# Rebalancing of the first GCN layer: dense against gathered blocks, hi/lo gathers that take in the per-ten overflow row, and placement of the counting buffers

A Trainium2 kernel in Tile, reviewed for correctness before it was run.

## The reference

~~~python
import numpy as np
import jax
import jax.numpy as jnp
def _softmax(x, axis=-1):
    return jax.nn.softmax(x, axis=axis)
def _gelu(x):
    return jax.nn.gelu(x, approximate=True)
def _silu(x):
    return jax.nn.silu(x)
def _sigmoid(x):
    return jax.nn.sigmoid(x)
def _layernorm(x, axis=-1, eps=1e-05):
    m = jnp.mean(x, axis=axis, keepdims=True)
    v = jnp.var(x, axis=axis, keepdims=True)
    return (x - m) / jnp.sqrt(v + eps)
def _scatter_add(tgt, idx, src, axis=0):
    return tgt.at[idx].add(src)
def _segment_sum(src, seg, n):
    return jax.ops.segment_sum(src, seg, n)
kernel_name = 'mk_gnn_resnorm_d1_gnn_r16_9d0d69'
def setup_inputs(seed: int=0):
    np.random.seed(seed)
    _w = jnp.asarray
    def _rec_inputs():
        import jax
        import jax.numpy as jnp
        _gk = jax.random.key(seed)
        x = -0.0003713 + 1 * jax.random.normal(jax.random.fold_in(_gk, 1), (6250, 256), jnp.float32)
        src = jax.random.randint(jax.random.fold_in(_gk, 2), (100000,), 0, 6250, jnp.int32)
        dst = jax.random.randint(jax.random.fold_in(_gk, 3), (100000,), 0, 6250, jnp.int32)
        _o = jnp.argsort(dst, stable=True)
        src = src[_o]
        dst = dst[_o]
        return (x, src, dst)
    x, src, dst = _rec_inputs()
    def _L0_gnn_setup():
        import jax, jax.numpy as jnp
        import numpy as np
        N_NODES = 3125
        def _gcn_layer(h_in, W, b, src, dst, norm_edge, n_nodes):
            h = h_in @ W
            msg = h[src] * norm_edge[:, None]
            agg = jax.ops.segment_sum(msg, dst, num_segments=n_nodes)
            return agg + b
        key = jax.random.key(seed)
        ks = jax.random.split(key, 8)
        n, c_in, c_out = (N_NODES, 256, 256)
        hid = 2 * c_out
        E = 50000
        x = jax.random.normal(ks[0], (n, c_in), dtype=jnp.float32)
        edge_index = jax.random.randint(ks[1], (2, E), 0, n, dtype=jnp.int64)
        def glorot(k, fan_in, fan_out):
            s = jnp.sqrt(6.0 / (fan_in + fan_out)).astype(jnp.float32)
            return jax.random.uniform(k, (fan_in, fan_out), jnp.float32, -s, s)
        return {'x': x, 'edge_index': edge_index, 'W1': glorot(ks[2], c_in, hid), 'b1': jnp.zeros((hid,), jnp.float32), 'W2': glorot(ks[3], hid, hid), 'b2': jnp.zeros((hid,), jnp.float32), 'W3': glorot(ks[4], hid, c_out), 'b3': jnp.zeros((c_out,), jnp.float32)}
    _L0_gnn_all = _L0_gnn_setup()
    _L0_gnn_in = {k: v for k, v in _L0_gnn_all.items() if k in ('W1', 'b1', 'W2', 'b2', 'W3', 'b3')}
    del _L0_gnn_all
    return {'x': x, 'src': src, 'dst': dst, 'L0_gnn_W1': _L0_gnn_in['W1'], 'L0_gnn_b1': _L0_gnn_in['b1'], 'L0_gnn_W2': _L0_gnn_in['W2'], 'L0_gnn_b2': _L0_gnn_in['b2'], 'L0_gnn_W3': _L0_gnn_in['W3'], 'L0_gnn_b3': _L0_gnn_in['b3']}
def reference(x, src, dst, L0_gnn_W1, L0_gnn_b1, L0_gnn_W2, L0_gnn_b2, L0_gnn_W3, L0_gnn_b3):
    import jax
    import jax.numpy as jnp
    def _L0_gnn_ref(x, edge_index, W1, b1, W2, b2, W3, b3):
        import jax, jax.numpy as jnp
        import numpy as np
        N_NODES = 3125
        def _gcn_layer(h_in, W, b, src, dst, norm_edge, n_nodes):
            h = h_in @ W
            msg = h[src] * norm_edge[:, None]
            agg = jax.ops.segment_sum(msg, dst, num_segments=n_nodes)
            return agg + b
        n = x.shape[0]
        loops = jnp.arange(n, dtype=edge_index.dtype)
        src = jnp.concatenate([edge_index[0], loops])
        dst = jnp.concatenate([edge_index[1], loops])
        deg = jax.ops.segment_sum(jnp.ones_like(dst, dtype=x.dtype), dst, num_segments=n)
        dinv = jnp.where(deg > 0, jax.lax.rsqrt(deg), 0.0)
        norm_edge = dinv[src] * dinv[dst]
        h = x
        for W, b in ((W1, b1), (W2, b2), (W3, b3)):
            h = jax.nn.relu(_gcn_layer(h, W, b, src, dst, norm_edge, n))
        return h
    edge_index = jnp.stack([src, dst])
    x = _layernorm(x + _L0_gnn_ref(x, edge_index, L0_gnn_W1, L0_gnn_b1, L0_gnn_W2, L0_gnn_b2, L0_gnn_W3, L0_gnn_b3), axis=-1)
    return x
_drawn_inputs = setup_inputs
def setup_inputs(seed=0):
    import zlib
    import numpy as np
    out = dict(_drawn_inputs(seed))
    spreads = {'L0_gnn_b1': (0.0, 0.267), 'L0_gnn_b2': (0.0, 0.1), 'L0_gnn_b3': (0.0, 0.1)}
    factors = {'L0_gnn_W1': 8.0}
    for name, (base, spread) in spreads.items():
        noise = np.random.default_rng([zlib.crc32(name.encode()), seed]).standard_normal(out[name].shape)
        drawn = base * np.exp(spread * noise) if base else spread * noise
        out[name] = jnp.asarray(drawn.astype(out[name].dtype))
    for name, factor in factors.items():
        out[name] = (out[name] * factor).astype(out[name].dtype)
    return out
~~~

## The kernel before

This version passed the check below.

Parts that the change does not touch are left out, as marked.

~~~python
from collections import deque
from contextlib import ExitStack
import concourse.bass as bass
import concourse.tile as tile
from concourse import mybir
from concourse.bass import ds
from concourse.masks import make_identity
from concourse._compat import with_exitstack
F32 = mybir.dt.float32
F32R = mybir.dt.float32r
BF16 = mybir.dt.bfloat16
I32 = mybir.dt.int32
U8 = mybir.dt.uint8
AF = mybir.ActivationFunctionType
ALU = mybir.AluOpType
DVE = mybir.EngineType.DVE
SP = mybir.EngineType.SP
POOL = mybir.EngineType.Pool
ACT = mybir.EngineType.Activation
P = 128
EPS = 1e-5
Q = 125
KF = 16
CAP = KF * P
GRP = 10
SOON = 2
LATE = 6
HOTS = 4
PIECE = 5
SPLIT = ((0, 0, 5), (1, 2, 8), (3, 4, 9))
SPLIT_ROWS = (10, 7, 11)
LOANED = 4
RETURN = 6
SHORT = 6
COPIED = 3
ALONE_COPIED = 3
SPARE = 1
COUNTING = 3
FEW = 24
BOTH_FROM = (28, 50, 50)
BOTH_LAG = 5
TEAM = 3
TEAMS = 4
HOME = 19
MANY = 29
ALONE = 2
G = 5
GB = Q // G
WIDE = 5
EVEN = Q // 16 * 16
def by_rows(queue, tile_rows, dram_rows, store=False):
    for s in (slice(0, EVEN), slice(EVEN, Q)):
        if store:
            queue.dma_start(out=dram_rows[s], in_=tile_rows[s])
        else:
            queue.dma_start(out=tile_rows[s], in_=dram_rows[s])
@with_exitstack
def general_path(ctx: ExitStack, tc: tile.TileContext, x, flat, wts, load_w3, room, out):
    nc = tc.nc
    w1_sb, w2_sb, w3_sb, b1, b2_sb, b3 = wts
    N, C = x.shape
    HID = w1_sb.shape[2]
    EC = flat.shape[1]
    E = flat.shape[0] * EC
    NB = (N + P - 1) // P
    NPAD = NB * P
    NBIN = NB + 1
    LAST = N - (NB - 1) * P
    NCH = (E + NB * (P - 1)) // P
    NST = NCH + 2
    KC = C // P
    KH = HID // P
    const = ctx.enter_context(tc.tile_pool(name="const", bufs=1))
    dram = ctx.enter_context(tc.tile_pool(name="dram", bufs=1, space=bass.MemoryType.DRAM))
    table0 = dram.tile([NPAD, C], F32, name="table0")
    table1 = dram.tile([NPAD, HID], F32, name="table1")
    table2 = dram.tile([NPAD, C], F32, name="table2")
    binned = dram.tile([P * NST, 1], I32, name="binned")
    b1_sb = const.tile([P, HID], F32, name="b1_sb")
    nc.scalar.dma_start(out=b1_sb, in_=bass.AP(tensor=b1.tensor, offset=b1.offset, ap=[[0, P], [1, HID]]))
    b3_sb = const.tile([P, C], F32, name="b3_sb")
    nc.scalar.dma_start(out=b3_sb, in_=bass.AP(tensor=b3.tensor, offset=b3.offset, ap=[[0, P], [1, C]]))
    agg = const.tile([P, NB, HID], F32, name="agg")
    dinv = const.tile([P, NB], F32, name="dinv")
    ident = const.tile([P, P], F32, name="ident")
    make_identity(nc, ident)
    cols_i = const.tile([P, P], I32, name="cols_i")
    nc.gpsimd.iota(cols_i, pattern=[[1, P]], base=0, channel_multiplier=0)
    cols = const.tile([P, P], F32, name="cols")
    nc.vector.tensor_copy(cols, cols_i)
    ones = const.tile([P, P], F32, name="ones")
    nc.vector.memset(ones, 1.0)
    sidx = const.tile([P, NST], I32, name="sidx")
    dlo = const.tile([P, NST], F32, name="dlo")
    blk_of = const.tile([1, NST], I32, name="blk_of")
    with tc.tile_pool(name="edges", bufs=1) as ep, \
            tc.tile_pool(name="scan", bufs=1) as sp, \
            tc.tile_pool(name="xin", bufs=4) as xp, \
            tc.tile_pool(name="ps_small", bufs=1, space=bass.MemoryType.PSUM) as pss:
        both = room[:, :2 * EC].bitcast(I32).rearrange("p (c t) -> p c t", t=2)
        nc.sync.dma_start(out=both, in_=flat)
        src_i = ep.tile([P, EC], I32, name="src_i", tag="e1")
        nc.vector.tensor_copy(src_i, both[:, :, 0])
        dst_i = ep.tile([P, EC], I32, name="dst_i", tag="e0")
        nc.vector.tensor_copy(dst_i, both[:, :, 1])
        pad = ep.tile([P, NST], I32, name="pad", tag="g0")
        nc.gpsimd.memset(pad, N * 256 + P)
        nc.sync.dma_start(out=binned.rearrange("(p g) o -> p (g o)", p=P), in_=pad)
        upper = ep.tile([P, P], F32, name="upper")
        part_i = ep.tile([P, 1], I32, name="part_i")
        nc.gpsimd.iota(part_i, pattern=[[0, 1]], base=0, channel_multiplier=1)
        part = ep.tile([P, 1], F32, name="part")
        nc.vector.tensor_copy(part, part_i)
        nc.vector.tensor_scalar(upper, cols, part, None, op0=ALU.is_gt)
        upper_eq = ep.tile([P, P], F32, name="upper_eq")
        nc.vector.tensor_scalar(upper_eq, cols, part, None, op0=ALU.is_ge)
        blk_i = ep.tile([P, EC], I32, name="blk_i", tag="e2")
# ... lines 118 to 124 left out
        cnt = ep.tile([P, NBIN], F32, name="cnt")
        for b in range(NBIN):
            eq = sp.tile([P, EC], BF16, name="eq")
            nc.vector.tensor_scalar(eq, blk, float(b), None, op0=ALU.is_equal, op1=ALU.add,
                                    accum_out=cnt[:, b:b + 1])
        tot_ps = pss.tile([P, NBIN], F32, name="tot_ps")
        nc.tensor.matmul(tot_ps, lhsT=ones, rhs=cnt, start=True, stop=True)
        tot_i = ep.tile([P, NBIN], I32, name="tot_i")
        nc.vector.tensor_scalar(tot_i, tot_ps, float(P - 1), None, op0=ALU.add)
        nch_i = ep.tile([P, NBIN], I32, name="nch_i")
        nc.vector.tensor_single_scalar(nch_i, tot_i, 7, op=ALU.logical_shift_right)
        nch = ep.tile([P, NBIN], F32, name="nch")
        nc.vector.tensor_copy(nch, nch_i)
        end = ep.tile([P, NBIN], F32, name="end")
        nc.vector.tensor_tensor_scan(end, ones[:, :NBIN], nch, 0.0, op0=ALU.mult, op1=ALU.add)
        first = ep.tile([P, NBIN], F32, name="first")
        nc.vector.tensor_sub(first, end, nch)
        before_ps = pss.tile([P, NBIN], F32, name="before_ps")
        nc.tensor.matmul(before_ps, lhsT=upper, rhs=cnt, start=True, stop=True)
        base = ep.tile([P, NBIN], F32, name="base")
        nc.vector.tensor_scalar(base, first, float(P), -1.0, op0=ALU.mult, op1=ALU.add)
        off = ep.tile([P, NBIN], F32, name="off")
# ... lines 147 to 149 left out
        for b in range(NBIN):
            mask = sp.tile([P, EC], I32, name="mask")
            nc.vector.tensor_scalar(mask, blk, float(b), None, op0=ALU.is_equal)
            rank = sp.tile([P, EC], F32, name="rank")
            nc.vector.tensor_tensor_scan(rank, ones[:, 0:1].to_broadcast([P, EC]), mask, off[:, b:b + 1], op0=ALU.mult, op1=ALU.add)
            nc.vector.copy_predicated(pos, mask, rank)
        pos_i = ep.tile([P, EC], I32, name="pos_i", tag="e0")
        nc.vector.tensor_copy(pos_i, pos)
        chunk_i = ep.tile([P, EC], I32, name="chunk_i", tag="e1")
        nc.vector.tensor_single_scalar(chunk_i, pos_i, 7, op=ALU.logical_shift_right)
        row_i = ep.tile([P, EC], I32, name="row_i", tag="e2")
# ... lines 161 to 169 left out
        totc_ps = pss.tile([NB, 1], F32, name="totc_ps")
        nc.tensor.matmul(totc_ps, lhsT=cnt[:, :NB], rhs=ones[:, 0:1], start=True, stop=True)
        totc_i = ep.tile([NB, 1], I32, name="totc_i")
        nc.vector.tensor_scalar(totc_i, totc_ps, float(P - 1), None, op0=ALU.add)
        nchc_i = ep.tile([NB, 1], I32, name="nchc_i")
        nc.vector.tensor_single_scalar(nchc_i, totc_i, 7, op=ALU.logical_shift_right)
        nchc = ep.tile([NB, 1], F32, name="nchc")
        nc.vector.tensor_copy(nchc, nchc_i)
        endc_ps = pss.tile([NB, 1], F32, name="endc_ps")
        nc.tensor.matmul(endc_ps, lhsT=upper_eq[:NB, :NB], rhs=nchc, start=True, stop=True)
        endc = ep.tile([NB, 1], F32, name="endc")
        nc.vector.tensor_copy(endc, endc_ps)
        chunk_no = ep.tile([NB, NST], I32, name="chunk_no", tag="g1")
        nc.gpsimd.iota(chunk_no, pattern=[[1, NST]], base=0, channel_multiplier=0)
        ended = ep.tile([NB, NST], F32, name="ended")
        nc.vector.tensor_scalar(ended, chunk_no, endc, None, op0=ALU.is_ge)
        for c0 in range(0, NST, 512):
            c1 = min(NST, c0 + 512)
            bo_ps = pss.tile([1, 512], F32, name="bo_ps")
            nc.tensor.matmul(bo_ps[:, :c1 - c0], lhsT=ones[:NB, 0:1], rhs=ended[:, c0:c1], start=True, stop=True)
            nc.vector.tensor_scalar(blk_of[:, c0:c1], bo_ps[:, :c1 - c0], float(NB - 1), None, op0=ALU.min)
        J = max(j for j in range(1, 25) if EC % j == 0)
        cols_b = ep.tile([P, P], BF16, name="cols_b")
        nc.vector.tensor_copy(cols_b, cols)
        lo_b = ep.tile([P, EC], BF16, name="lo_b")
        nc.vector.tensor_copy(lo_b, lo_i)
        blk_b = ep.tile([P, EC], BF16, name="blk_b")
        nc.vector.tensor_copy(blk_b, blk)
        deg_ps = pss.tile([P, NB], F32, name="deg_ps")
# ... lines 199 to 210 left out
        deg = ep.tile([P, NB], F32, name="deg")
        nc.vector.tensor_scalar(deg, deg_ps, 1.0, None, op0=ALU.add)
        root = ep.tile([P, NB], F32, name="root")
        nc.scalar.activation(root, deg, AF.Sqrt)
        nc.vector.reciprocal(dinv, root)
        real = ep.tile([P, 1], F32, name="real")
        nc.vector.tensor_scalar(real, part, float(LAST), None, op0=ALU.is_lt)
        nc.vector.tensor_mul(dinv[:, NB - 1:NB], dinv[:, NB - 1:NB], real)
        for b in range(NB):
            n = min(P, N - b * P)
            x_t = xp.tile([P, C], F32, name="x_t")
# ... lines 222 to 226 left out
        got = ep.tile([P, NST], I32, name="got", tag="g0")
        nc.sync.dma_start(out=got, in_=binned.rearrange("(p g) o -> p (g o)", p=P))
        nc.vector.tensor_single_scalar(sidx, got, 8, op=ALU.logical_shift_right)
        got_lo = ep.tile([P, NST], I32, name="got_lo", tag="g1")
# ... lines 231 to 233 left out
    onehot = ctx.enter_context(tc.tile_pool(name="onehot", bufs=6))
    work = ctx.enter_context(tc.tile_pool(name="work", bufs=2))
    small = ctx.enter_context(tc.tile_pool(name="small", bufs=4))
    ps_acc = ctx.enter_context(tc.tile_pool(name="ps_acc", bufs=4, space=bass.MemoryType.PSUM))
    ps_tr = ctx.enter_context(tc.tile_pool(name="ps_tr", bufs=2, space=bass.MemoryType.PSUM))
    ps_mm = ctx.enter_context(tc.tile_pool(name="ps_mm", bufs=2, space=bass.MemoryType.PSUM))
    AHEAD = 3
    def aggregate(table, width):
        accs = {}
        def sums(g):
# ... lines 244 to 247 left out
            hot = onehot.tile([P, P], F32, name="hot")
            nc.vector.tensor_scalar(hot, cols, dlo[:, g:g + 1], None, op0=ALU.is_equal)
            acc = ps_acc.tile([P, HID], F32, name="acc")
# ... lines 251 to 262 left out
    def transposed(b, width):
        k_n = width // P
        z = work.tile([P, HID], F32, name="z")
        nc.scalar.activation(z[:, :width], agg[:, b, :width], AF.Copy, scale=dinv[:, b:b + 1])
        zt_ps = ps_tr.tile([P, KH, P], F32, name="zt_ps")
        for k in range(k_n):
            nc.tensor.transpose(zt_ps[:, k, :], z[:, k * P:(k + 1) * P], ident)
        zt = work.tile([P, KH, P], F32, name="zt")
# ... lines 271 to 273 left out
    for b in range(NB):
        zt = transposed(b, C)
        y_ps = ps_mm.tile([P, HID], F32, name="mm")
        for k in range(KC):
            nc.tensor.matmul(y_ps, lhsT=zt[:, k, :], rhs=w1_sb[:, k, :], start=(k == 0), stop=(k == KC - 1))
        y = work.tile([P, HID], F32, name="y")
# ... lines 280 to 284 left out
    for b in range(NB):
        zt = transposed(b, HID)
        ht_ps = ps_mm.tile([P, KH, P], F32, name="mm")
# ... lines 288 to 291 left out
        ht = work.tile([P, KH, P], F32, name="ht")
        for f in range(KH):
            nc.scalar.activation(ht[:, f, :], ht_ps[:, f, :], AF.Relu, bias=b2_sb[:, f:f + 1])
        u_ps = ps_mm.tile([P, HID], F32, name="mm")
# ... lines 296 to 300 left out
    eps = const.tile([P, 1], F32, name="eps")
    nc.vector.memset(eps, EPS)
    for b in range(NB):
        n = min(P, N - b * P)
        xr = work.tile([P, C], F32, name="xr")
        nc.sync.dma_start(out=xr[:n], in_=x[b * P:b * P + n, :])
        y = work.tile([P, HID], F32, name="y")
        nc.vector.scalar_tensor_tensor(y[:n, :C], agg[:n, b, :C], dinv[:n, b:b + 1], b3_sb[:n],
                                       op0=ALU.mult, op1=ALU.add)
        r = work.tile([P, C], F32, name="r")
        nc.vector.scalar_tensor_tensor(r[:n], y[:n, :C], 0.0, xr[:n], op0=ALU.max, op1=ALU.add)
        stats = small.tile([P, nc.vector.BN_STATS_DIM], F32, name="stats")
        nc.vector.bn_stats(stats[:n], r[:n])
        mv = small.tile([P, nc.vector.BN_AGGR_DIM], F32, name="mv")
        nc.vector.bn_aggr(mv[:n], stats[:n])
        sd = small.tile([P, 1], F32, name="sd")
        nc.scalar.activation(sd[:n], mv[:n, 1:2], AF.Sqrt, bias=eps[:n])
        rs = small.tile([P, 1], F32, name="rs")
        nc.vector.reciprocal(rs[:n], sd[:n])
        o = work.tile([P, C], F32, name="o")
        nc.vector.tensor_scalar(o[:n], r[:n], mv[:n, 0:1], rs[:n], op0=ALU.subtract, op1=ALU.mult)
        nc.scalar.dma_start(out=out[b * P:b * P + n, :], in_=o[:n])
def rows_of(room, g):
    at = g // 10 * 2560 % room.shape[1]
    return room[:Q, at:at + 2560].rearrange("p (b c) -> p b c", b=10)
@with_exitstack
def sorted_path(ctx: ExitStack, tc: tile.TileContext, x, edges, starts, found, wts, biases, room, late, out):
# ... lines 328 to 332 left out
    N, C = x.shape
    HID = w1_sb.shape[2]
    EC = d.shape[1]
    NB = N // Q
    KC = C // P
    KH = HID // P
    NG = NB // GRP
    CUTS = NB // PIECE
    const = ctx.enter_context(tc.tile_pool(name="sconst", bufs=1))
    dram = ctx.enter_context(tc.tile_pool(name="sdram", bufs=1, space=bass.MemoryType.DRAM))
    tables = [dram.tile([N + 1, w], F32, name=f"tab{i}") for i, w in enumerate((C, HID, C))]
    both_halves = [dram.tile([N + 1, 2 * C], F32, name=f"both{n}") for n in range(2)]
    kept = dram.tile([MANY, Q, NB * Q], U8, name="kept")
    all_parts = const.tile([P, NB, 2 * C], F32R, name="parts")
    parts = all_parts[:Q]
    src = const.tile([P, NB, KF], I32, name="ssrc")
    dlo = const.tile([P, NB, KF + 1], F32, name="sdlo")
    rest = const.tile([P, NG, 2], I32, name="rest")
    dinv = const.tile([Q, NB], F32, name="sdinv")
    NW = -(-MANY * GB // Q)
    slots = const.tile([P, NW, 2, Q], BF16, name="slots")
    ps_mat = ctx.enter_context(tc.tile_pool(name="sps_mat", bufs=1, space=bass.MemoryType.PSUM))
    mat_bank = ps_mat.tile([P, HID], F32, name="mat_ps")
    win_bank = ps_mat.tile([P, HID], F32, name="win_ps")
    ident_r = const.tile([P, P], F32R, name="ident_r")
    ident = ident_r.bitcast(F32)
    cols = const.tile([P, P], F32, name="scols")
    loops = const.tile([P, P], U8, name="loops")
    own0 = const.tile([Q, 1], F32, name="own0")
    scratch = w2_sb.rearrange("p k n -> p (k n)")
    held, idle = {}, {}
    def free(name, bank=None):
        held[name] -= 1
        if name in idle:
            idle[name].append(bank)
    def take(name, most):
        while held.get(name, 0) >= most:
            yield 1
        held[name] = held.get(name, 0) + 1
    common = deque([win_bank])
    early_copy = [None]
    def one_of_common(left):
# ... lines 375 to 442 left out
    with tc.tile_pool(name="sdeg1", bufs=1) as dp1, tc.tile_pool(name="sdeg", bufs=2) as dp, \
            tc.tile_pool(name="ps_deg", bufs=2, space=bass.MemoryType.PSUM) as psd:
        ed = dp1.tile([P, NB, KF, 2], I32, name="ed")
        last_x = dp1.tile([P, GRP * C], F32, name="last_x")[:Q].rearrange("p (b c) -> p b c", b=GRP)
# ... lines 447 to 454 left out
        VS = Q + 1
        same = dp1.tile([P, P], F32, name="same")
        keys_i = dp1.tile([P, G * NB], I32, name="keys_i")
        base_i = dp1.tile([P, NB], I32, name="base_i")
        low_i = dp1.tile([P, 2], I32, name="slow_i")
        low = dp1.tile([P, 2], F32, name="slow")
        ones_b = dp1.tile([P, 1], BF16, name="ones_b")
        step = dp1.tile([P, Q], F32, name="step")
        eps = const.tile([P, 1], F32, name="seps")
        zero = dp1.tile([1, HID], F32, name="szero")
        keys = const.tile([P, G * NB], BF16, name="keys")
        own_i = dp1.tile([Q, 1], I32, name="sown_i")
        member = dp1.tile([P, NB], BF16, name="member")
        hot_rest = dp1.tile([P, NG, Q], BF16, name="hot_rest")
# ... lines 469 to 478 left out
        def beyond():
            behind = dp1.tile([P, NB], F32, name="behind")
            nc.vector.tensor_sub(behind, ends, more)
            here = dp1.tile([P, NB], F32, name="here")
# ... lines 483 to 486 left out
            place = dp1.tile([P, NG], F32, name="place")
            nc.vector.reduce_sum(place, behind.rearrange("p (g b) -> p g b", b=GRP), axis=mybir.AxisListType.X)
            place_i = dp1.tile([P, NG], I32, name="place_i")
# ... lines 490 to 494 left out
        def rest_counted():
# ... lines 496 to 500 left out
            node = dp1.tile([P, NB], F32, name="node")
            nc.vector.tensor_mul(node, of, member)
            nodes = dp1.tile([P, NG], F32, name="nodes")
# ... lines 504 to 506 left out
        def counted(g):
# ... lines 508 to 510 left out
            near = dp.tile([P, 2, GRP, KF], BF16, name="near")
# ... lines 512 to 514 left out
            full = dp.tile([P, GRP, VS], BF16, name="sfull")
            nc.vector.tensor_tensor(full, every, dlo[:, gs, KF - 1:KF].to_broadcast([P, GRP, VS]), op=ALU.is_gt)
            begun = dp.tile([P, GRP, VS], BF16, name="begun")
            nc.vector.tensor_tensor(begun, every, dlo[:, gs, 0:1].to_broadcast([P, GRP, VS]), op=ALU.is_gt)
            part_ps = psd.tile([VS, GRP, KF], F32, name="part_ps")
            full_ps = psd.tile([VS, GRP], F32, name="full_ps")
# ... lines 521 to 527 left out
            below = dp.tile([VS, GRP, KF], F32, name="sbelow")
            nc.vector.tensor_scalar(below, part_ps, low[:VS, 1:2], None, op0=ALU.is_lt)
            n_part = dp.tile([VS, GRP], F32, name="n_part")
            nc.vector.reduce_sum(n_part, below, axis=mybir.AxisListType.X)
            n_below = dp.tile([VS, GRP], F32, name="n_below")
            nc.vector.scalar_tensor_tensor(n_below, full_ps, float(KF), n_part, op0=ALU.mult, op1=ALU.add)
            deg_ps = psd.tile([Q, GRP], F32, name="sdeg_ps")
            nc.tensor.matmul(deg_ps, lhsT=step[:VS, :], rhs=n_below, start=True, stop=False)
            nc.tensor.matmul(deg_ps, lhsT=hot_rest[:, g // GRP, :], rhs=member[:, gs], start=False, stop=True)
            root = dp.tile([Q, GRP], F32, name="sroot")
# ... lines 538 to 541 left out
            for b in range(GRP):
                if g >= 2 * GRP and b % 2:
                    nc.vector.tensor_scalar(v[:, b, :], v[:, b, :], dinv[:, g + b:g + b + 1], None, op0=ALU.mult)
                else:
                    nc.scalar.activation(v[:, b, :], v[:, b, :], AF.Copy, scale=dinv[:, g + b:g + b + 1])
                if b % 5 == 4:
                    by_rows(nc.sync, v[:, b - 4:b + 1, :],
                            tables[0][(g + b - 4) * Q:(g + b + 1) * Q, :].rearrange("(b p) c -> p b c", p=Q), store=True)
            yield
        def in_parts(g):
# ... lines 552 to 554 left out
        with tc.manual_schedule():
            soon, later = range(0, 3 * GRP, GRP), range(3 * GRP, NB, GRP)
            load_edges(SP, nc.sync, [g + b for g in soon for b in range(4)])
            load_x(nc.sync, rows_of(room, 3 * GRP), 3 * GRP)
            load_edges(SP, nc.sync, [g + b for g in later for b in range(4)])
            load_edges(ACT, nc.scalar, [g + b for g in soon for b in range(4, 8)])
# ... lines 561 to 566 left out
            for table in (*tables, *both_halves):
                nc.sync.dma_start(out=table[N:N + 1, :], in_=zero[:, :table.shape[1]])
            nc.vector.tensor_copy(cols, keys_i[:, :P])
            nc.vector.tensor_copy(ident_r, same)
# ... lines 571 to 574 left out
            def search():
                nonlocal idle_slots
                if idle_slots > 0:
                    idle_slots -= 1
                else:
                    idle_slots = next(searches) // 2
            stages = [counted(g) for g in range(0, NB, GRP)]
            for k in range(NG + 2):
# ... lines 583 to 589 left out
            while seen == 0:
                next(searches)
            for g in range(2 * GRP, NB, GRP):
                in_parts(g)
            late_w()
            nc.vector.tensor_copy(keys, keys_i)
    MW = -(-NB * Q // 4 // 8) * 8
    places = made, *used = [room[:Q, n * MW:(n + 1) * MW].bitcast(U8)[:, :NB * Q].rearrange("p (k v) -> p k v", v=Q)
                            for n in range(3)]
    HW = -(-WIDE * (Q + G * NB) // 2 // 4) * 4
    hot_rooms = [room[:, 3 * MW + n * HW:][:, :HW].bitcast(BF16)[:, :WIDE * (Q + G * NB)] for n in range(2)]
    first_rows = [room[:, at:at + C] for at in range(3 * MW + 2 * HW, room.shape[1] - 4 * C - C + 1, C)]
    b1_sb = room[:, room.shape[1] - 4 * C:][:, :HID]
    turned = [room[:, room.shape[1] - n * C:][:, :KC * Q].rearrange("p (k v) -> p k v", v=Q) for n in (2, 1)]
    pair = KH * 2 * Q
    zt2, ht2 = [room[:, room.shape[1] - n * pair:][:, :pair].rearrange("p (k v) -> p k v", v=2 * Q) for n in (2, 1)]
    wide_rows = [room[:, at:at + HID] for at in range(MW, room.shape[1] - 2 * pair - HID + 1, HID)]
    team_sums = [wide_rows.pop()[:Q] for _ in range(TEAM)]
    last_rows = [room[:, at:at + C] for at in range(3 * MW, room.shape[1] - C + 1, C)]
    x_rows = [last_rows.pop()[:Q] for _ in range(2)]
    turn = 0
    onehot = ctx.enter_context(tc.tile_pool(name="sonehot", bufs=3))
    work = ctx.enter_context(tc.tile_pool(name="swork", bufs=2))
    small = ctx.enter_context(tc.tile_pool(name="ssmall", bufs=4))
    early = ctx.enter_context(ExitStack())
    one = early.enter_context(ExitStack())
    pairs = one.enter_context(tc.tile_pool(name="spairs", bufs=1))
    hot_stores = deque([pairs.tile([P, WIDE * (Q + G * NB)], BF16, name="hot_pair"), *hot_rooms])
    pieces = one.enter_context(tc.tile_pool(name="spieces", bufs=5))
    def split_rows_of(stack, name, i, width):
        pool = stack.enter_context(tc.tile_pool(name=name, bufs=1))
        return deque(pool.tile([P, 2 * width], F32R, name=f"halves{n}") for n in range(SPLIT_ROWS[i]))
    split = split_rows_of(one, "sfirst_split", 0, C)
    nc.sync.dma_start(out=b1_sb, in_=bass.AP(tensor=b1.tensor, offset=b1.offset, ap=[[0, P], [1, HID]]))
    ps_cols = ctx.enter_context(tc.tile_pool(name="sps_cols", bufs=1, space=bass.MemoryType.PSUM))
    near = ps_cols.tile([P, 512], F32, name="near_cols")
    near_cols = near[:, :G * NB]
    nc.vector.tensor_copy(near_cols, keys)
    ps_sum = ctx.enter_context(tc.tile_pool(name="sps_sum", bufs=1, space=bass.MemoryType.PSUM))
    accs = [ps_sum.tile([P, HID], F32, name=f"sacc{n}") for n in range(3)]
    mm_bank = ps_sum.tile([P, HID], F32, name="smm")
    tr_bank = ps_sum.tile([P, HID], F32, name="str")
    common += accs + [mm_bank, tr_bank, mat_bank]
    def counts(blocks, places, rush=0, at_once=False):
        def bank_for_pair():
            if at_once:
                return common.popleft() if len(common) > SPARE and len(full) < COUNTING else None
            if held.get("tr", 0) == 0:
                held["tr"] = 1
                return tr_bank
        def bank_back(bank):
            if at_once:
                common.append(bank)
            else:
                cooling.append(ticks + SOON)
        def compared(out, numbers):
            shape = list(out.shape)
# ... lines 647 to 733 left out
    RING = 3
# ... lines 735 to 858 left out
    def layer(i, width, gathered, dense, after, rows, first=0, spacing=1.0, extras=(), filler=None):
# ... lines 860 to 879 left out
        def go_fixed(chunk):
            for item in list(fixed):
                if item[0] <= chunk:
                    wait = next(item[1], None)
                    if wait is None:
                        fixed.remove(item)
                    else:
                        item[0] = chunk + wait
        def go(chunk):
            for item in list(going):
                if item[0] <= chunk + late:
                    wait = next(item[1], None)
                    if wait is None:
                        going.remove(item)
                    else:
                        item[0] = chunk + late + min(wait, item[2])
        def need(chunk, name, most):
            nonlocal late
# ... lines 898 to 901 left out
        def sum_bank(name, most):
            nonlocal late
            if i == 0:
                while not common:
# ... lines 906 to 908 left out
                    go(chunk)
                return common.popleft()
            need(now, name, most)
            return idle[name].pop(0)
        def ended(chunk, b, acc, bank="acc"):
            most = LATE if chunk < total - 2 * KF else 1
            going.append([chunk + late + min((3, SOON, LATE)[i], most), after(b, acc, bank), most])
            for item in going:
                item[2] = most
        team_ended[0] = lambda b, acc, bank: ended(now, b, acc, bank)
        hots = []
        def more_hots():
            c0 = len(hots) * HOTS
            n = min(HOTS, len(gathered) * (KF + 1) - c0)
            if n > 0:
                at = gathered[0] * (KF + 1) + c0
                hot = onehot.tile([P, HOTS, Q], F32R, name="shot")
                nc.vector.tensor_tensor(hot[:, :n], near_cols[:, :Q].unsqueeze(1).to_broadcast([P, n, Q]),
                                        dlo.rearrange("p b j -> p (b j)")[:, at:at + n].unsqueeze(2).to_broadcast([P, n, Q]),
                                        op=ALU.is_equal)
                hots.append(hot)
        def converted(m, c):
            piece = pieces.tile([Q, PIECE, Q], F32R, name="piece")
            convert = nc.vector.tensor_copy if i == 2 and c % 4 == 1 else nc.scalar.copy
            made_or_read = places[m % len(places)] if i == 0 else used[m % 2] if m else made
            convert(piece, made_or_read[:, c * PIECE:(c + 1) * PIECE, :])
            return piece
        got = [None] * (done // PIECE)
        landed, split_rows = {}, {}
        hi_lag, lo_lag, lag = SPLIT[i]
        def of_both(c):
            return items[c][1] is not None and items[c][1] >= BOTH_FROM[i]
        def halved(c):
            return 0 <= c < total and items[c][1] is not None and not of_both(c) and i > 0
        acc = None
        shared, rows = rows[:2], rows[2:]
        def gather(c):
            nonlocal turn
            n, b, j = items[c]
            table = both_halves[i // 2] if of_both(c) else tables[i]
            if b is None:
                row, at = shared[n % 2], rest[:, n, 0:1]
            elif of_both(c):
                row, at = split.popleft(), src[:, b, j:j + 1]
                split_rows[c] = row
            else:
                row, at = rows[turn % len(rows)], src[:, b, j:j + 1]
                (landed if i > 0 else split_rows)[c] = row
                turn += 1
            nc.gpsimd.indirect_dma_start(out=row, out_offset=None, in_=table,
                                         in_offset=bass.IndirectOffsetOnAxis(ap=at, axis=0))
        def product(c):
            nonlocal acc
            n, b, j = items[c]
            if b is None:
                return
            if j == 0:
                acc = sum_bank("acc", 2 if i == 1 else 3)
                if i != 1:
                    nc.tensor.matmul(acc[:Q], lhsT=ident_r[:Q, :Q], rhs=parts[:, b], start=True, stop=False)
            if i == 1 and j == KF - LATE:
                by_rows(nc.sync, own_row, tables[1][b * Q:(b + 1) * Q, :])
            several = [(j, split_rows.pop(c))]
            if j == KF - 1:
                several.append((KF, shared[b // GRP % 2]))
            for k, row in several:
                at = n * (KF + 1) + k
                if at % HOTS == 0:
                    more_hots()
                hot = hots[at // HOTS][:, at % HOTS]
                if row.dtype != F32R:
                    hot = hot.bitcast(F32)
                size = min(row.shape[1], HID)
                for c0 in range(0, row.shape[1], size):
                    nc.tensor.matmul(acc[:Q, :size], lhsT=hot, rhs=row[:, c0:c0 + size], start=(i == 1 and k == c0 == 0),
                                     stop=(k == KF and c0 + size == row.shape[1]))
            halves = several[0][1]
            if i == 1 and halves in loaned:
                on_loan.remove(halves)
            if halves.dtype == F32R and (returning is None or halves not in loaned):
                split.append(halves)
            if j == KF - 1:
                if i == 1:
                    nc.scalar.activation(own_row, own_row, AF.Copy, scale=dinv[:, b:b + 1])
                ended(now, b, acc)
        ahead = 4 if i == 2 else 2
        bank = "acc_d" if i == 2 else "acc"
        with tc.manual_schedule():
            more_hots()
            to_sum = 0
            for chunk in range(total + (BOTH_LAG, SHORT, lag)[i]):
                now = chunk
                if i == 1:
                    lag = SPLIT[i][2] if returning is None else max(SHORT, SPLIT[i][2] - (chunk - returning) // 2)
                elif chunk >= lag > BOTH_LAG and (items[min(chunk, total) - lag][1] or 0) >= BOTH_FROM[i]:
                    lag -= 1
                if chunk < total:
                    gather(chunk)
                if halved(chunk - hi_lag):
                    halves = split_rows[chunk - hi_lag] = split.popleft()
                    if i == 1 and halves in loaned:
                        on_loan.append(halves)
                    nc.scalar.copy(halves[:, :width], landed[chunk - hi_lag])
                if halved(chunk - lo_lag):
                    halves = split_rows[chunk - lo_lag]
                    nc.vector.tensor_sub(halves[:, width:], landed.pop(chunk - lo_lag), halves[:, :width].bitcast(F32))
                while to_sum <= chunk - lag:
                    product(to_sum)
                    to_sum += 1
                go(chunk)
                go_fixed(chunk)
                until = min(len(dense) * NB, begun + int((chunk + 1 - first) * NB / spacing))
                if i == 0:
                    until = min(until, done + 4)
                if chunk >= total - 1:
                    until = len(dense) * NB
                while done < until:
                    m, k = divmod(done, NB)
                    if k == 0:
                        if chunk < total - 1 and (len(there) <= m or there[m] > chunk):
                            break
                        assert len(there) > m
# ... lines 1031 to 1033 left out
                    if k % PIECE == 0:
                        while len(got) < min(len(dense) * CUTS, done // PIECE + 1 + ahead):
                            n, c = divmod(len(got), CUTS)
                            if n > m and (len(there) <= n or there[n] > chunk):
                                break
                            got.append(converted(n, c))
                    nc.tensor.matmul(acc_d[:Q], lhsT=got[done // PIECE][:, k % PIECE, :], rhs=parts[:, k],
                                     start=(k == 0), stop=(k == NB - 1))
                    done += 1
                    if k == NB - 1:
                        finished += 1
                        ended(chunk, dense[m], acc_d, bank)
            assert not fixed
            while going:
                late += 1
                go(chunk)
                if filler is not None:
                    next(filler, None)
            while filler is not None and begun % PIECE:
# ... lines 1053 to 1059 left out
    def after1(b, acc, bank):
        got = []
        yield from take("zs", 2)
        zs = work.tile([Q, HID], F32, name="szs")
# ... lines 1064 to 1084 left out
        y = work.tile([Q, HID], F32, name="st")
# ... lines 1086 to 1090 left out
    def after2(b, acc, bank):
        got = []
        soon = SOON + 2
        if bank == "acc":
            yield from take("zs", 2)
            zs = work.tile([Q, HID], F32, name="szs")
# ... lines 1097 to 1166 left out
        u = work.tile([Q, HID], F32, name="st").rearrange("p (h c) -> p h c", h=2)
# ... lines 1168 to 1175 left out
        for to, h in runs:
# ... lines 1177 to 1179 left out
            else:
                nc.scalar.copy(parts[:, to, :C], u[:, h])
        here = [(to, h) for to, h in runs if to.start not in waiting]
        yield SOON
        for to, h in here:
            nc.vector.tensor_sub(parts[:, to, C:], u[:, h], parts[:, to, :C].bitcast(F32))
    def after3(b, acc, bank):
# ... lines 1187 to 1190 left out
        y = work.tile([Q, HID], F32, name="szs")[:, :C]
# ... lines 1192 to 1195 left out
        r_o = work.tile([Q, HID], F32, name="st")
# ... lines 1197 to 1199 left out
        stats = small.tile([Q, nc.vector.BN_STATS_DIM], F32, name="sstats")
        nc.vector.bn_stats(stats, r)
        mv = small.tile([Q, nc.vector.BN_AGGR_DIM], F32, name="smv")
        nc.vector.bn_aggr(mv, stats)
        sd = small.tile([Q, 1], F32, name="ssd")
        nc.scalar.activation(sd, mv[:, 1:2], AF.Sqrt, bias=eps[:Q])
        yield SOON
        rs = small.tile([Q, 1], F32, name="srs")
        nc.vector.reciprocal(rs, sd)
        nc.vector.tensor_scalar(o, r, mv[:, 0:1], rs, op0=ALU.subtract, op1=ALU.mult)
        free("y")
        by_rows(nc.scalar, o, out[b * Q:(b + 1) * Q, :], store=True)
    now = 0
    few, many, every = list(range(FEW)), list(range(MANY)), list(range(NB))
    def both_stored(n, first):
        for b in (*range(first, NB, GRP // 2), *range(0, first, GRP // 2)):
            to = slice(b, b + GRP // 2)
            by_rows(nc.sync, parts[:, to].bitcast(F32),
                    both_halves[n][b * Q:(b + GRP // 2) * Q, :].rearrange("(b p) c -> p b c", p=Q), store=True)
            yield 5
    def steps(b):
        return (NB - b) * KF + NG - b // GRP
    def other_parts():
        for g in (0, GRP):
            for h in range(0, GRP, PIECE):
# ... lines 1225 to 1229 left out
                yield 1
    first = 16
    spacing = 14.0
    layer(0, C, every[FEW:], few, after1, first_rows, first, spacing, [(0, other_parts()), (2, both_stored(0, 2 * GRP)), (0, searches), (1, counts(few, places, GB, True))])
    assert len(common) == 7
    def last_weights():
        load_w2()
        load_w3()
        yield 1
    one.close()
    two = early.enter_context(ExitStack())
    pairs = two.enter_context(tc.tile_pool(name="slate_pairs", bufs=1))
    hot_stores = deque(pairs.tile([P, WIDE * (Q + G * NB)], BF16, name=f"hot_pair{n}") for n in range(2))
    split = split_rows_of(two, "swide_split", 1, HID)
    split += loaned
    own_row = two.enter_context(tc.tile_pool(name="sown_row", bufs=1)).tile([P, HID], F32, name="own_row")[:Q]
    groups = [every[g * TEAM:(g + 1) * TEAM] for g in range(TEAMS)]
    gap = (steps(TEAM * TEAMS) - 60) // (MANY - FEW)
    layer(1, HID, every[TEAM * TEAMS:], [], after2, wide_rows,
          extras=[(5, last_weights()), (1, teams(groups)), (20, home())]
          + [(10 + gap * n, counts([b], (made,))) for n, b in enumerate(many[FEW:])]
          + [(steps(TEAM * TEAMS) - 2 * KF, fetch_first())], filler=ahead_of_time())
    assert begun % PIECE == 0
    there[:] = [0]
    fetch(many[1], 6)
    early.close()
    b3_sb = ctx.enter_context(tc.tile_pool(name="slate_bias", bufs=1)).tile([P, C], F32, name="sb3")
    nc.sync.dma_start(out=b3_sb, in_=bass.AP(tensor=b3.tensor, offset=b3.offset, ap=[[0, P], [1, C]]))
    pieces = ctx.enter_context(tc.tile_pool(name="slate_pieces", bufs=6))
    split = split_rows_of(ctx, "ssplit", 2, C)
    spacing = (steps(MANY) - 14) / (MANY - begun / NB)
    layer(2, C, every[MANY:], many, after3, last_rows, 4, spacing)
@with_exitstack
def kernel_body(ctx: ExitStack, tc: tile.TileContext, x, edges, dst, w1, b1, w2, b2, w3, b3, out):
    nc = tc.nc
    N, C = x.shape
    HID = w1.shape[1]
    NB = N // Q
    NT = NB + 1
    EC = (edges.shape[0] - CAP) // P
    KC = C // P
    KH = HID // P
    flat = edges[:P * EC, :].rearrange("(p c) t -> p c t", p=P)
    wpool = ctx.enter_context(tc.tile_pool(name="weights", bufs=1))
    w13 = wpool.tile([P, KC * HID], F32, name="w13")
    w1_sb = w13.rearrange("p (k n) -> p k n", n=HID)
    w3_sb = w13.rearrange("p (k n) -> p k n", n=C)
    w2_sb = wpool.tile([P, KH, HID], F32, name="w2_sb")
    b2_sb = wpool.tile([P, KH], F32, name="b2_sb")
    room = wpool.tile([P, 40 * C], F32, name="room")
    d = wpool.tile([P, EC], F32, name="d")
    nxt = wpool.tile([P, 1], F32, name="nxt")
    ones = wpool.tile([P, 1], F32, name="fones")
    starts = wpool.tile([1, NT], I32, name="starts")
    other = wpool.tile([1, 1], I32, name="other")
    line = wpool.tile([P, NT], F32, name="line")
    more = wpool.tile([P, NB], F32, name="more")
    ends = wpool.tile([P, NB], F32, name="ends")
    with tc.tile_pool(name="find", bufs=1) as fp, \
            tc.tile_pool(name="ps_find", bufs=1, space=bass.MemoryType.PSUM) as psf:
        d_i = fp.tile([P, EC], I32, name="d_i")
        next_i = fp.tile([P, 1], I32, name="next_i")
        far_i = fp.tile([P, EC], I32, name="far_i")
# ... lines 1293 to 1302 left out
        thr_i = fp.tile([P, NT], I32, name="thr_i")
        thr = fp.tile([P, NT], F32, name="thr")
        own_i = fp.tile([NT, 1], I32, name="own_i")
        own = fp.tile([NT, 1], F32, name="own_thr")
        ident = fp.tile([P, P], F32, name="fident")
        within = fp.tile([P, NB], F32, name="within")
        warm = fp.tile([1, 1], F32, name="warm")
        with tc.manual_schedule():
# ... lines 1311 to 1328 left out
            full = fp.tile([P, NT], F32, name="full")
            nc.vector.tensor_scalar(full, thr, nxt, None, op0=ALU.is_gt)
            sel = fp.tile([P, NT], F32, name="sel")
            nc.vector.scalar_tensor_tensor(sel, thr, d[:, 0:1], full, op0=ALU.is_gt, op1=ALU.subtract)
            half = (EC + 1) // 2
            row_ps = [psf.tile([NT, half], F32, name=f"row_ps{h}") for h in range(2)]
            tot_ps = psf.tile([NT, 2], F32, name="ftot_ps")
# ... lines 1336 to 1340 left out
            falls = fp.tile([P, 2, EC], F32, name="falls")
# ... lines 1342 to 1344 left out
            parts = fp.tile([NT, 2], F32, name="parts")
            for h in range(2):
                c0, c1 = h * half, min(EC, (h + 1) * half)
                below = fp.tile([NT, half], F32, name=f"below{h}")
                nc.vector.tensor_scalar(below[:, :c1 - c0], row_ps[h][:, :c1 - c0], own, None, op0=ALU.is_lt, op1=ALU.add,
                                        accum_out=parts[:, h:h + 1])
            tot = fp.tile([NT, 2], F32, name="ftot")
            nc.vector.tensor_copy(tot, tot_ps)
            in_row = fp.tile([NT, 1], F32, name="in_row")
            nc.vector.scalar_tensor_tensor(in_row, parts[:, 0:1], parts[:, 1:2], tot[:, 1:2], op0=ALU.add, op1=ALU.mult)
            at = fp.tile([NT, P], F32, name="at")
            nc.vector.scalar_tensor_tensor(at, tot[:, 0:1].to_broadcast([NT, P]), float(EC),
                                           in_row.to_broadcast([NT, P]), op0=ALU.mult, op1=ALU.add)
            line_ps = psf.tile([P, NT], F32, name="line_ps")
            nc.tensor.matmul(line_ps, lhsT=at, rhs=ident[:NT, :NT], start=True, stop=True)
            bad = fp.tile([P, 1], F32, name="bad")
            nc.vector.reduce_sum(bad, falls, axis=mybir.AxisListType.XY)
            bad_ps = psf.tile([1, 1], F32, name="bad_ps")
# ... lines 1363 to 1365 left out
            length = fp.tile([P, NB], F32, name="length")
# ... lines 1367 to 1369 left out
            over = fp.tile([1, NB], F32, name="over")
            n_over = fp.tile([1, 1], F32, name="n_over")
# ... lines 1372 to 1382 left out
_INS = ["x", "edges", "dst", "L0_gnn_W1", "L0_gnn_b1", "L0_gnn_W2", "L0_gnn_b2", "L0_gnn_W3", "L0_gnn_b3"]
def kernel(**inputs):
# ... lines 1385 to 1401 left out
    for name in _INS:
        a = arrays[name]
        feeds[f"in_{name}"] = a
        args.append(nc.dram_tensor(f"in_{name}", a.shape, mybir.dt.from_np(a.dtype), kind="ExternalInput").ap())
    args.append(nc.dram_tensor("out_0", inputs["x"].shape, F32, kind="ExternalOutput").ap())
# ... lines 1407 to 1411 left out
~~~

## The change

The first layer's work is re-split: 22 destination blocks go through count matrices instead of 24, and gathers from block 26 on read the table that holds both float32r halves. The overflow row of a group of ten is now read from that table too, so its product runs as float32r. The dedicated one-hot buffer is dropped. A third counting buffer instead comes from landing rows in `room` once the float32 gathers are over, and the space saved pays for one more split row. The unused second `both` table and the per-layer switch go, and the pacing of the dense products is adjusted.

~~~diff
--- before.py
+++ after.py
@@ -26,20 +26,21 @@
 SOON = 2
 LATE = 6
 HOTS = 4
 PIECE = 5
-SPLIT = ((0, 0, 5), (1, 2, 8), (3, 4, 9))
-SPLIT_ROWS = (10, 7, 11)
+SPLIT_ROWS = (11, 7, 11)
 LOANED = 4
 RETURN = 6
 SHORT = 6
 COPIED = 3
 ALONE_COPIED = 3
 SPARE = 1
 COUNTING = 3
-FEW = 24
-BOTH_FROM = (28, 50, 50)
+FEW = 22
+BOTH_FROM = 26
 BOTH_LAG = 5
+SPLIT = ((0, 0, BOTH_LAG), (1, 2, 8), (3, 4, 9))
+EXTRA = 0
 TEAM = 3
 TEAMS = 4
 HOME = 19
 MANY = 29
@@ -340,9 +341,9 @@
     CUTS = NB // PIECE
     const = ctx.enter_context(tc.tile_pool(name="sconst", bufs=1))
     dram = ctx.enter_context(tc.tile_pool(name="sdram", bufs=1, space=bass.MemoryType.DRAM))
     tables = [dram.tile([N + 1, w], F32, name=f"tab{i}") for i, w in enumerate((C, HID, C))]
-    both_halves = [dram.tile([N + 1, 2 * C], F32, name=f"both{n}") for n in range(2)]
+    both_halves = dram.tile([N + 1, 2 * C], F32, name="both")
     kept = dram.tile([MANY, Q, NB * Q], U8, name="kept")
     all_parts = const.tile([P, NB, 2 * C], F32R, name="parts")
     parts = all_parts[:Q]
     src = const.tile([P, NB, KF], I32, name="ssrc")
@@ -563,9 +564,9 @@
             numbers()
             load_edges(POOL, nc.gpsimd, range(8, GRP))
             beyond()
             load_edges(POOL, nc.gpsimd, [g + b for g in range(GRP, NB, GRP) for b in range(8, GRP)])
-            for table in (*tables, *both_halves):
+            for table in (*tables, both_halves):
                 nc.sync.dma_start(out=table[N:N + 1, :], in_=zero[:, :table.shape[1]])
             nc.vector.tensor_copy(cols, keys_i[:, :P])
             nc.vector.tensor_copy(ident_r, same)
             nc.vector.tensor_copy(loops, same)
@@ -597,8 +598,9 @@
     places = made, *used = [room[:Q, n * MW:(n + 1) * MW].bitcast(U8)[:, :NB * Q].rearrange("p (k v) -> p k v", v=Q)
                             for n in range(3)]
     HW = -(-WIDE * (Q + G * NB) // 2 // 4) * 4
     hot_rooms = [room[:, 3 * MW + n * HW:][:, :HW].bitcast(BF16)[:, :WIDE * (Q + G * NB)] for n in range(2)]
+    late_hot_room = room[:, 3 * MW + 2 * HW + 2 * C:][:, :HW].bitcast(BF16)[:, :WIDE * (Q + G * NB)]
     first_rows = [room[:, at:at + C] for at in range(3 * MW + 2 * HW, room.shape[1] - 4 * C - C + 1, C)]
     b1_sb = room[:, room.shape[1] - 4 * C:][:, :HID]
     turned = [room[:, room.shape[1] - n * C:][:, :KC * Q].rearrange("p (k v) -> p k v", v=Q) for n in (2, 1)]
     pair = KH * 2 * Q
@@ -612,10 +614,9 @@
     work = ctx.enter_context(tc.tile_pool(name="swork", bufs=2))
     small = ctx.enter_context(tc.tile_pool(name="ssmall", bufs=4))
     early = ctx.enter_context(ExitStack())
     one = early.enter_context(ExitStack())
-    pairs = one.enter_context(tc.tile_pool(name="spairs", bufs=1))
-    hot_stores = deque([pairs.tile([P, WIDE * (Q + G * NB)], BF16, name="hot_pair"), *hot_rooms])
+    hot_stores = deque(hot_rooms)
     pieces = one.enter_context(tc.tile_pool(name="spieces", bufs=5))
     def split_rows_of(stack, name, i, width):
         pool = stack.enter_context(tc.tile_pool(name=name, bufs=1))
         return deque(pool.tile([P, 2 * width], F32R, name=f"halves{n}") for n in range(SPLIT_ROWS[i]))
@@ -936,19 +937,24 @@
         got = [None] * (done // PIECE)
         landed, split_rows = {}, {}
         hi_lag, lo_lag, lag = SPLIT[i]
         def of_both(c):
-            return items[c][1] is not None and items[c][1] >= BOTH_FROM[i]
+            n, b, _ = items[c]
+            return i == 0 and (n * GRP if b is None else b) >= BOTH_FROM
         def halved(c):
-            return 0 <= c < total and items[c][1] is not None and not of_both(c) and i > 0
+            return 0 <= c < total and items[c][1] is not None and i > 0
         acc = None
+        of_ten = {}
         shared, rows = rows[:2], rows[2:]
         def gather(c):
             nonlocal turn
             n, b, j = items[c]
-            table = both_halves[i // 2] if of_both(c) else tables[i]
+            table = both_halves if of_both(c) else tables[i]
+            if (i, b, j) == (0, BOTH_FROM, BOTH_LAG + 1):
+                hot_stores.appendleft(late_hot_room)
             if b is None:
-                row, at = shared[n % 2], rest[:, n, 0:1]
+                row, at = split.popleft() if of_both(c) else shared[n % 2], rest[:, n, 0:1]
+                of_ten[n] = row
             elif of_both(c):
                 row, at = split.popleft(), src[:, b, j:j + 1]
                 split_rows[c] = row
             else:
@@ -969,9 +975,9 @@
             if i == 1 and j == KF - LATE:
                 by_rows(nc.sync, own_row, tables[1][b * Q:(b + 1) * Q, :])
             several = [(j, split_rows.pop(c))]
             if j == KF - 1:
-                several.append((KF, shared[b // GRP % 2]))
+                several.append((KF, of_ten[b // GRP]))
             for k, row in several:
                 at = n * (KF + 1) + k
                 if at % HOTS == 0:
                     more_hots()
@@ -995,14 +1001,12 @@
         bank = "acc_d" if i == 2 else "acc"
         with tc.manual_schedule():
             more_hots()
             to_sum = 0
-            for chunk in range(total + (BOTH_LAG, SHORT, lag)[i]):
+            for chunk in range(total + (SHORT if i == 1 else lag)):
                 now = chunk
                 if i == 1:
                     lag = SPLIT[i][2] if returning is None else max(SHORT, SPLIT[i][2] - (chunk - returning) // 2)
-                elif chunk >= lag > BOTH_LAG and (items[min(chunk, total) - lag][1] or 0) >= BOTH_FROM[i]:
-                    lag -= 1
                 if chunk < total:
                     gather(chunk)
                 if halved(chunk - hi_lag):
                     halves = split_rows[chunk - hi_lag] = split.popleft()
@@ -1018,9 +1022,9 @@
                 go(chunk)
                 go_fixed(chunk)
                 until = min(len(dense) * NB, begun + int((chunk + 1 - first) * NB / spacing))
                 if i == 0:
-                    until = min(until, done + 4)
+                    until = min(until, done + 3)
                 if chunk >= total - 1:
                     until = len(dense) * NB
                 while done < until:
                     m, k = divmod(done, NB)
@@ -1210,13 +1214,13 @@
         free("y")
         by_rows(nc.scalar, o, out[b * Q:(b + 1) * Q, :], store=True)
     now = 0
     few, many, every = list(range(FEW)), list(range(MANY)), list(range(NB))
-    def both_stored(n, first):
+    def both_stored(first):
         for b in (*range(first, NB, GRP // 2), *range(0, first, GRP // 2)):
             to = slice(b, b + GRP // 2)
             by_rows(nc.sync, parts[:, to].bitcast(F32),
-                    both_halves[n][b * Q:(b + GRP // 2) * Q, :].rearrange("(b p) c -> p b c", p=Q), store=True)
+                    both_halves[b * Q:(b + GRP // 2) * Q, :].rearrange("(b p) c -> p b c", p=Q), store=True)
             yield 5
     def steps(b):
         return (NB - b) * KF + NG - b // GRP
     def other_parts():
@@ -1228,10 +1232,10 @@
                 yield 1
                 nc.vector.tensor_sub(parts[:, gs, C:], held_x, parts[:, gs, :C].bitcast(F32))
                 yield 1
     first = 16
-    spacing = 14.0
-    layer(0, C, every[FEW:], few, after1, first_rows, first, spacing, [(0, other_parts()), (2, both_stored(0, 2 * GRP)), (0, searches), (1, counts(few, places, GB, True))])
+    spacing = 15.0
+    layer(0, C, every[FEW:], few, after1, first_rows, first, spacing, [(0, other_parts()), (2, both_stored(2 * GRP)), (0, searches), (1, counts(many[:FEW + EXTRA], places, GB, True))])
     assert len(common) == 7
     def last_weights():
         load_w2()
         load_w3()
@@ -1243,12 +1247,12 @@
     split = split_rows_of(two, "swide_split", 1, HID)
     split += loaned
     own_row = two.enter_context(tc.tile_pool(name="sown_row", bufs=1)).tile([P, HID], F32, name="own_row")[:Q]
     groups = [every[g * TEAM:(g + 1) * TEAM] for g in range(TEAMS)]
-    gap = (steps(TEAM * TEAMS) - 60) // (MANY - FEW)
+    gap = (steps(TEAM * TEAMS) - 60) // (MANY - FEW - EXTRA)
     layer(1, HID, every[TEAM * TEAMS:], [], after2, wide_rows,
           extras=[(5, last_weights()), (1, teams(groups)), (20, home())]
-          + [(10 + gap * n, counts([b], (made,))) for n, b in enumerate(many[FEW:])]
+          + [(10 + gap * n, counts([b], (made,))) for n, b in enumerate(many[FEW + EXTRA:])]
           + [(steps(TEAM * TEAMS) - 2 * KF, fetch_first())], filler=ahead_of_time())
     assert begun % PIECE == 0
     there[:] = [0]
     fetch(many[1], 6)
~~~

## The check

The check is the build for the chip, then a run in the instruction-level simulator with its race detector on. The run must end, and the outputs must be finite and agree with the reference within bounds. The ways it can end:

A. it passes
B. a data race: two accesses to the same memory (SBUF, PSUM or DRAM) that nothing orders, a PSUM bank conflict among them
C. a semaphore race: a wait that different increments can meet, or an increment or clear that is not ordered with a wait and can change what the wait sees
D. deadlock or hang: instructions wait on each other for ever, whether the build finds the cycle, the simulator stops, or the run times out
E. NaN or inf turns up in an output or on the way
F. wrong values: finite, but they differ from the reference by more than the check allows
G. a read of memory that was never written or still holds another tile's data, or an access out of bounds
H. the build refuses the kernel: no space, an operand or instruction that the hardware rules do not allow, or a check of the builder such as low-precision accumulation
I. the chip stops the program with an error

## The review, before the run

Sizes: NB=50, Q=125, C=256, KF=16; `room` has 10240 columns. MW=1568 and HW=940, so `3 * MW + 2 * HW` = 6584.

**`late_hot_room` over live landing rows.**
- It covers columns 7096..8036. `first_rows` start at 6584 in steps of 256, ten rows ending at 9144. The room skips the two `shared` rows and overlaps the first four of the eight rotating rows. `b1_sb` (9216) and `turned` (9728) are clear.
- It is released at the gather of (26, 6). Products run five chunks behind, so everything through (26, 0) has been issued by then.
- The last float32 row belongs to (25, 15), whose product was issued two chunks earlier. From block 26 on, `split.popleft()` supplies the rows.
- `shared[0]` is still needed for blocks 26 to 29 and is outside the region.
- All of this is one tile, `room`, so the WAR from matmul to compare is tracked. Safe.

**Split rows.**
- Groups 3 and 4 (30 and 40 >= 26) each take a row that is never returned, because only `several[0][1]` goes back. That leaves 9 of 11.
- With lag 5 and the gather ahead of the product, 6 are live at most. The deque cannot run dry.

**Overflow row.**
- `of_ten[b // GRP]` is keyed by group, so block 29 still gets group 2's float32 shared row while block 30 gets its own.
- A 512-wide float32r row makes `size` 512 and keeps `hot` as F32R. The identity product over `parts[:, b]` has already started all 512 columns, so both widths accumulate legally.
- `stop` falls on the k == KF product in either case.
- The conditional inside the tuple assignment parses as intended.
- Layers 1 and 2 get False from `of_both`, hence `shared[n % 2]` as before.

**`both_halves` written before read.**
- Ten stores go out from chunk 2, five chunks apart, so all are issued before about chunk 52.
- The first read is at block 26: 4*16 plus the group item, so chunk 65. The old distance (24 to 28) was the same.
- Row N is zeroed in the `(*tables, both_halves)` loop.

**Loop bounds.** Lags stay 5, 8 and 9, and the tails stay 5, `SHORT` and 9. The deleted `elif` could never fire with the old constants.

**Dense pace.**
- Total is 28*16+3 = 451 chunks. The cap of 3 per chunk needs about 367 chunks for 1100 products, starting near 16, so about chunk 383.
- `assert len(there) > m` at chunk 450 has slack, unless counting with two hot stores (until about chunk 72) is far slower.

**SBUF.** One bf16 pair buffer (3750 bytes) leaves and one split row (2048 bytes) arrives, so the layer-0 pools shrink. DRAM shrinks too.

**Numerics.** The overflow row now uses hi + lo in float32r, as the other late gathers already did.

**Least trusted: the counting generators, whose bodies are not shown.**
- In layer 0 `hot_stores` starts with 2 entries instead of 3. Layer 1 already lives with two.
- In layer 1 there are now seven `counts([b], (made,))` with gap 552//7 = 78, against 110 before. All write the single place `made`.
- A block has 25 windows, about 13 pairs, on one `tr` bank. At 6 ticks a pair that is about 78 chunks, the whole gap.
- The last starts at 478, before `fetch_first` at 580. An overrun past 78 with no guard would mix two blocks in `made` and give wrong counts in layer 2.
- A leftover `BOTH_FROM[i]` or `both_halves[n]` in hidden lines would stop the build. Every visible use was converted.

No visible line breaks; what remains is the hidden counting pace.

A 0.70, B 0.03, C 0.01, D 0.05, E 0.01, F 0.08, G 0.04, H 0.07, I 0.01

Forecast: A

## The result

The version passed the check. It also gave the right result on a Trainium2 chip.

## An earlier try

An earlier version of this change produced NaN or inf:

~~~text
NonfiniteError: room_61 has 57 nan elements, 0.178125%
~~~

From that version to this one:

~~~diff
--- before.py
+++ after.py
@@ -943,19 +943,19 @@
         def halved(c):
             return 0 <= c < total and items[c][1] is not None and i > 0
         acc = None
         of_ten = {}
         shared, rows = rows[:2], rows[2:]
         def gather(c):
             nonlocal turn
             n, b, j = items[c]
             table = both_halves if of_both(c) else tables[i]
-            if (b, j) == (BOTH_FROM, BOTH_LAG + 1):
+            if (i, b, j) == (0, BOTH_FROM, BOTH_LAG + 1):
                 hot_stores.appendleft(late_hot_room)
             if b is None:
                 row, at = split.popleft() if of_both(c) else shared[n % 2], rest[:, n, 0:1]
                 of_ten[n] = row
             elif of_both(c):
                 row, at = split.popleft(), src[:, b, j:j + 1]
                 split_rows[c] = row
             else:
                 row, at = rows[turn % len(rows)], src[:, b, j:j + 1]
~~~

## Why

The decisive place is the buffer handed to the counting code during layer 0: `hot_stores.appendleft(late_hot_room)`.

**Space.** MW=1568 and HW=940, so `late_hot_room` covers columns 7096 to 8036 of `room`. `first_rows` are ten rows from 6584 to 9144. `shared` takes the first two (up to 7096), so the new buffer lies over the first four of the eight rotating landing rows. `b1_sb` starts at 9216.

**Time in layer 0.**
- The release comes at the gather of (26, 6). At that point products with lag 5 have been issued through (26, 0).
- The last float32 landing row belongs to (25, 15), issued earlier still. From block 26 on rows come from `split.popleft()`, so nothing lands there again.
- `shared[0]`, which blocks 26 to 29 still need, lies outside the region.
- All views belong to one tile, so Tile orders the compares after the products that read the rows. A release well before the last product that reads the first four rotating rows could let compares precede that product in program order. Tile would keep that order, and the product would read one-hots (not run).

**Time in the other layers.** The guard is `(i, b, j) == (0, BOTH_FROM, BOTH_LAG + 1)`, and the earlier try decides how much it matters. That try tested only `(b, j)`, and it ended with `room_61 has 57 nan elements`.
- Layer 1 gathers `every[TEAM * TEAMS:]`, blocks 12 to 49, so it reaches (26, 6) again. Layer 2 starts at block 29 and does not.
- `gather` looks up `hot_stores` by name, so in layer 1 it pushed the region into the new deque.
- There `wide_rows` has 13 rows from 1568 to 8224. `team_sums` popped the last three, which cover 6688 to 8224. The region lies wholly inside the team sums.
- With `i` tested, the rebinding `hot_stores = deque(pairs.tile(...` drops the late room before layer 1.

**Split rows.** `split.append(halves)` returns only `several[0][1]`, so the overflow rows of groups 3 and 4 stay out. Of 11 rows, 9 remain, and at most 6 are live (lag 5 plus the row gathered before the product). Seven rows in all would have left 5, and `popleft` would have met an empty deque (not run).

**Overflow row.** `of_ten[b // GRP]` gives group 2 its float32 shared row and groups 3 and 4 their own 512-wide rows. The product takes `size` and the dtype of `hot` from the row. The identity product over `parts[:, b]` has already started all 512 columns, so either width accumulates correctly. Keeping `shared[b // GRP % 2]` would have read the wrong row for groups 3 and 4 (not run).

**The table.** The ten stores of `both_stored` are issued at chunks 2 to 47. The first gather of `both_halves` comes at about chunk 65, and the DRAM tile carries the dependency. Row N is zeroed in the `(*tables, both_halves)` loop.

**Pace.** 1100 dense products at no more than 3 a chunk take at least 367 of 451 chunks. In layer 1, seven `counts` passes now share `made` at a gap of 78.

**Not settled.** The try shows that the guard was necessary, but not which instruction met the NaN. One-hot pairs read as float32 are finite, so float32 sums read as bfloat16 are a possible route. 32000 elements fits both [125, 256] and [128, 250], so the count names no single operand. The pass shows that the counting pace holds on the checked inputs, but not whether a guard or the spacing alone protects `made`.

## On a chip

The version also gave the right result on a Trainium2 chip, so nothing that the simulator leaves out spoiled the result in that run. This rests on the stated result; nothing shown covers other inputs or speed.

## The review in hindsight

The forecast was right. The steps that carried it were the column arithmetic for `late_hot_room`, the timing of its release against (25, 15), and the split-row count of 9 against 6.

There is one real gap. The review checked the new buffer only against layer 0's layout. It wrote "Layers 1 and 2 get False from `of_both`", which concerns the landing row of the overflow, and it never said what keeps the `appendleft` from running in layer 1. The earlier try shows that this was the sharpest edge: layer 1 passes through block 26 too, and there columns 7096 to 8036 are team sums. The `i` in the tuple closes it, and comparing `wide_rows` and `team_sums` with the region would have shown why it has to be there.

The least trust went to the counting generators, above all their pace in layer 1. Their bodies are left out, so the doubt was fair, and the pass answered it for the checked inputs.

## What to carry to other kernels

When one function body serves several phases and a change adds a one-time release of memory, check that the trigger can fire in the intended phase only. Then compare the released region with what every other phase keeps at those addresses. A dependency tracker orders accesses to a shared region but does not preserve data that another view overwrites. When rows are taken from a pool and never returned, count the rest against the largest number live at once.
